# A change to a kernel

A Trainium2 kernel in raw Bass. Each change is traced through the code before it is run; then its result is given, and at the end why.

## The inputs

From the reference program:

~~~python
kernel_name = 'mk_adaln_ffn_d2_seqx_r8_968af3'
~~~

The reference program's inputs, by name, type and shape:

~~~text
x: float32 [32, 128, 128]
cond_512: float32 [32, 64]
L0_cond_weight: float32 [128, 128]
L0_cond_bias: float32 [128]
L0_cond_affine_w: float32 [128, 64]
L0_cond_affine_b: float32 [128]
L0_ffn_Wg: float32 [128, 8]
L0_ffn_W1: float32 [8, 128, 176]
L0_ffn_W2: float32 [8, 128, 176]
L0_ffn_W3: float32 [8, 176, 128]
L0_ffn_Ws1: float32 [128, 352]
L0_ffn_Ws2: float32 [128, 352]
L0_ffn_Ws3: float32 [352, 128]
L1_cond_down_project: float32 [128, 32]
L1_cond_down_gamma: float32 [64, 32]
L1_cond_down_beta: float32 [64, 32]
L1_cond_up_project: float32 [32, 128]
L1_cond_up_gamma: float32 [64, 128]
L1_cond_up_beta: float32 [64, 128]
L1_ffn_ln1_g: float32 [128]
L1_ffn_ln1_b: float32 [128]
L1_ffn_w_qkv: float32 [128, 384]
L1_ffn_b_qkv: float32 [384]
L1_ffn_w_o: float32 [128, 128]
L1_ffn_b_o: float32 [128]
L1_ffn_ln2_g: float32 [128]
L1_ffn_ln2_b: float32 [128]
L1_ffn_gate_w: float32 [128, 8]
L1_ffn_gate_b: float32 [8]
L1_ffn_W1: float32 [8, 128, 512]
L1_ffn_b1: float32 [8, 512]
L1_ffn_W2: float32 [8, 512, 128]
L1_ffn_b2: float32 [8, 128]
~~~

## The kernel

This version passes the check below. Parts that the changes do not touch are left out, as marked.

~~~python
from contextlib import ExitStack
import numpy as np
import concourse.bass as bass
from concourse import mybir
F32 = mybir.dt.float32
F32R = mybir.dt.float32r
BF16 = mybir.dt.bfloat16
U32 = mybir.dt.uint32
I32 = mybir.dt.int32
ALU = mybir.AluOpType
ACT = mybir.ActivationFunctionType
AX_X = mybir.AxisListType.X
P = 128
SEQS = 32
TOK = SEQS * P
GT = 4
GROUPS = SEQS // GT
GW = GT * P
E = 8
TOPK = 2
COND = 64
SLOTS = 256
REGION = TOK + SLOTS
ETILES = TOK * TOPK // SLOTS + E
MAXT = TOK // SLOTS
ROW = P + 1
# ... lines 27 to 34 left out
EPS = 1e-5
# ... lines 36 to 48 left out
V_BIAS, V_AFFB, V_LN1G, V_LN1B, V_LN2G, V_LN2B, V_BQ, V_BK = range(8)
R_BV, R_BO, R_GB = 0, P, 2 * P
# ... lines 51 to 68 left out
def rounds(engine, total, unroll, head=0, tail=0):
    for n in range(head):
        yield n, n % unroll, n // unroll
    with engine.Fori(0, (total - head - tail) // unroll) as i:
        for u in range(unroll):
            yield i * unroll + (head + u), u, i + head // unroll
    for n in range(total - tail, total):
        yield n, n % unroll, n // unroll
def first(n):
    return isinstance(n, int) and n == 0
def is_last(n, total):
    return isinstance(n, int) and n == total - 1
def wait(engine, sem, value):
    if not (isinstance(value, int) and value <= 0):
        engine.wait_ge(sem, value)
def hold(m, engine, sem, value):
    wait(engine, sem, value)
    if not isinstance(value, int):
        engine.sem_inc(m.passed, 1)
class Chain:
    def __init__(self, m, engine, sem, per=0):
        self.m = m
        self.engine, self.sem, self.per, self.base, self.count = engine, sem, per, 0, 0
    def begin(self, n):
        self.base, self.count = n * self.per, 0
    def __call__(self, instruction):
        self.count += 1
        instruction.then_inc(self.sem, 1)
        hold(self.m, self.engine, self.sem, self.base + self.count)
def late(n, ahead=2):
    return isinstance(n, int) and n >= GROUPS - ahead
def bc(ap, *shape):
    return ap.to_broadcast(list(shape))
class Machine:
    def __init__(self, nc, ctx):
        self.nc, self.ctx = nc, ctx
    def sb(self, name, shape, dt=F32, ctx=None):
        return (ctx or self.ctx).enter_context(self.nc.sbuf_tensor(name, shape, dt))
    def ps(self, name, shape, ctx, dt=F32):
        return ctx.enter_context(self.nc.psum_tensor(name, shape, dt))
    def sem(self, name):
        return self.ctx.enter_context(self.nc.semaphore(name))
    def sems(self, *names):
        return [self.sem(n) for n in names]
# ... lines 113 to 115 left out
    m.X = m.sb("X", [P, SEQS, P])
    m.X3 = m.sb("X3", [P, SEQS, P])
    m.V = m.sb("V", [P, SEQS, P])
    m.const = m.sb("const", [P, C_END])
    m.vec = m.sb("vec", [P, 8])
    m.rows = m.sb("rows", [P, R_END])
    m.tri = m.sb("tri", [P, P], BF16)
    m.ones = m.sb("ones", [P, P], BF16)
    m.ident = m.const[:, C_ID:C_ID + P]
# ... lines 125 to 128 left out
    m.tail = m.sb("tail", [P, 2 * E, 2, ROW])
# ... lines 130 to 137 left out
    m.gate = m.sb("gate", [P, E])
    m.late_ld, m.gb_in = m.sems("late_ld", "gb_in")
    m.xbuf = nc.dram_tensor("dispatch_rows", (E * REGION + E * SLOTS, ROW), F32, kind="Internal").ap()
# ... lines 141 to 146 left out
    sb = lambda n, s: m.sb(n, s, ctx=ctx)
    return (sb("xT", [P, TOK]), sb("WT", [P, P]), sb("IG0", [P, P + E]), sb("Ws1", [P, HS]), sb("Ws2", [P, HS]),
            sb("Ws3", [P, 3, P]), m.sem("first_ld"), m.sem("rest_ld"), m.sem("x_ld"))
def setup(m, d, loads):
    nc = m.nc
    xT, WT, IG, Ws1, Ws2, Ws3, first_ld, rest_ld, x_ld = loads
    with ExitStack() as ctx:
# ... lines 154 to 159 left out
        root, guess = m.sb("root", [P, SEQS], ctx=ctx), m.sb("guess", [P, SEQS], ctx=ctx)
        gbrow = m.sb("gbrow", [SEQS, 2 * DOWN + 2 * P], ctx=ctx)
        ps = m.ps("ps_setup", [P, 3, 512], ctx)
        (loaded, styled, squared, pe_st, pe_dc, pe_gb, gb_copied, summed, rooted, gb_out, cleared, newton) = m.sems(
            "loaded", "styled", "squared", "pe_st", "pe_dc", "pe_gb", "gb_copied", "summed", "rooted", "gb_out",
            "set_cleared", "newton")
        with nc.Block() as block:
# ... lines 167 to 187 left out
            def _(pool):
                nc.gpsimd.memset(m.ones[:], 1.0)
                nc.gpsimd.memset(m.tail[:], 0.0).then_inc(cleared, 1)
            @block.tensor
            def _(pe):
                pe.wait_ge(loaded, 16 * 6)
                nc.tensor.matmul(ps[:, 0, 0:SEQS], affT[:], condT[:], start=True, stop=True).then_inc(pe_st, 1)
                nc.tensor.matmul(ps[0:SEQS, 1, 0:2 * DOWN + 2 * P], condT[:], gb[:], start=True,
                                 stop=True).then_inc(pe_gb, 1)
                pe.wait_ge(squared, 2)
                nc.tensor.matmul(ps[:, 2, 0:SEQS], sq[:], ssq[:], start=True, stop=True).then_inc(pe_dc, 1)
            @block.scalar
            def _(act):
                act.wait_ge(gb_copied, 1)
                act.dma_start(m.gb_dram, gbrow[:]).then_inc(gb_out, 16)
                act.wait_ge(summed, 1)
                nc.scalar.activation(root[:], dsum[:], ACT.Sqrt).then_inc(rooted, 1)
                act.wait_ge(gb_out, 16)
                act.dma_start(m.gbD[:], m.gb_dram[:, 0:2 * DOWN].unsqueeze(0).to_broadcast(
                    [P, SEQS, 2 * DOWN])).then_inc(m.gb_in, 16)
            @block.vector
            def _(dve):
                c = Chain(m, dve, newton)
                dve.wait_ge(loaded, 16 * 6)
                nc.vector.tensor_tensor(sq[:], WT[:], WT[:], ALU.mult).then_inc(squared, 1)
                dve.wait_ge(pe_st, 1)
                nc.vector.tensor_scalar(m.styles[:], ps[:, 0, 0:SEQS], float(1 / np.sqrt(COND)),
                                        m.vec[:, V_AFFB:V_AFFB + 1], ALU.mult, ALU.add).then_inc(styled, 1)
                dve.wait_ge(pe_gb, 1)
                nc.vector.tensor_copy(gbrow[:], ps[0:SEQS, 1, 0:2 * DOWN + 2 * P]).then_inc(gb_copied, 1)
                dve.wait_ge(styled, 1)
                nc.vector.tensor_tensor(ssq[:], m.styles[:], m.styles[:], ALU.mult).then_inc(squared, 1)
# ... lines 220 to 222 left out
                nc.vector.tensor_scalar(dsum[:], ps[:, 2, 0:SEQS], 1e-8, None, ALU.add).then_inc(summed, 1)
# ... lines 224 to 227 left out
                dve.wait_ge(rooted, 1)
# ... lines 229 to 233 left out
ROUTE_LINKS = 5
class Router:
    def __init__(self, m, ctx, tag, bias):
        self.m, self.bias = m, bias
        self.logits = [m.sb(f"logits{tag}{b}", [P, GT, E], ctx=ctx) for b in range(2)]
# ... lines 239 to 242 left out
        self.prod = [m.sb(f"prod{tag}{b}", [P, GT, TOPK, E], ctx=ctx) for b in range(2)]
        self.index = [m.sb(f"index{tag}{b}", [P, GT * TOPK], U32, ctx=ctx) for b in range(2)]
        self.hot = [m.sb(f"hot{tag}{b}", [P, GT, TOPK, E], ctx=ctx) for b in range(2)]
        self.row = [m.sb(f"row{tag}{b}", [P, GT, TOPK, ROW], ctx=ctx) for b in range(2)]
        (self.link, self.got, self.masked, self.ranked,
# ... lines 248 to 265 stand in the diff
    chain(ins)
    for t in range(GT):
        ins = nc.vector.max_index(r.choice[b][:, t, :], r.best[b][:, t, :], r.logits[b][:, t, :])
    chain(ins)
    nc.vector.tensor_tensor(m.diff[:, tiles], r.best[b][:, :, 1], r.best[b][:, :, 0], ALU.subtract)
# ... lines 271 to 273 left out
    nc.vector.tensor_tensor(r.mask[b][:], r.hot[b][:, :, 0, :], r.hot[b][:, :, 1, :], ALU.add).then_inc(r.masked, 1)
def route_rank(r, pe, n, b, rank):
    m, nc = r.m, r.m.nc
    pe.wait_ge(r.masked, n + 1)
    wait(pe, r.indexed, n)
    for t in range(GT + 1):
        out = rank[:, t * E:(t + 1) * E]
        for u in range(min(t + 1, GT)):
            ins = nc.tensor.matmul(out, m.tri[:] if u == t else m.ones[:], r.mask[b][:, u, :],
                                   start=(u == 0), stop=(u == min(t, GT - 1)), skip_group_check=True)
    ins.then_inc(r.ranked, 1)
def route_index(r, dve, chain, n, b, i, rank):
# ... lines 286 to 290 left out
    nc.vector.tensor_tensor(m.base[:, 0:E], m.base[:, 0:E], rank[:, GT * E:(GT + 1) * E], ALU.add)
    chain(nc.vector.tensor_tensor(r.prod[b][:], r.hot[b][:],
                                  bc(r.slot[b][:].unsqueeze(2), P, GT, TOPK, E), ALU.mult))
    hold(m, dve, r.scattered[b], r.sends * i)
    nc.vector.tensor_copy(r.row[b][:, :, :, P:].bitcast(U32), m.ids[:, tiles, :].unsqueeze(3))
# ... lines 296 to 317 stand in the diff
    with ExitStack() as ctx:
        sb = lambda name, shape: m.sb(name + tag, shape, ctx=ctx)
# ... lines 320 to 326 left out
        link, ended, tabled, exped, tails, spare = m.sems(*(s + tag for s in (
# ... lines 328 to 332 left out
        def fill(engine, experts):
            engine.wait_ge(ended, 1)
            for e in experts:
                at = engine.value_load(m.table[0:1, 2 * ETILES + e:2 * ETILES + e + 1],
# ... lines 337 to 339 left out
        with nc.Block() as block:
            @block.scalar
            def _(act):
                nc.scalar.activation(ex[:], m.diff[:], ACT.Exp).then_inc(exped, 1)
                fill(act, range(E // 2, E))
            @block.sync
            def _(sp):
                sp.dma_start(m.xbuf[E * REGION:].rearrange("(e a p) c -> p e a c", a=2, p=P), m.tail[:, E:]
                             ).then_inc(spare, 16)
                fill(sp, range(E // 2))
                sp.wait_ge(tails, 16 * E)
                sp.wait_ge(spare, 16)
            @block.vector
            def _(dve):
# ... lines 354 to 375 left out
                with nc.allow_low_precision(reason="whole numbers below 2^24"):
                    v.tensor_reduce(m.table[:, ETILES:2 * ETILES], val2[:], AX_X, ALU.add).then_inc(tabled, 1)
# ... lines 378 to 383 left out
def layer0(m, loads):
# ... lines 385 to 387 left out
    with ExitStack() as ctx:
        sb = lambda n, s, dt=F32: m.sb(n, s, dt, ctx)
        xm = [sb(f"xm{b}", [P, GT, P]) for b in range(2)]
        y = [sb(f"y{b}", [P, GW]) for b in range(2)]
        xf = [sb(f"xf{b}", [P, GW]) for b in range(2)]
        s = [sb(f"s{q}", [P, GW]) for q in range(2)]
        h = [[sb(f"h{b}{k}", [P, GW]) for k in range(3)] for b in range(2)]
        psY = m.ps("psY", [P, 512], ctx)
        psN = m.ps("psN", [P, 2, 512], ctx)
# ... lines 397 to 402 stand in the diff
         added) = m.sems("scaled", "projected", "biased", "clipped", "nat0", "nat_copied0",
                         "up_a", "up_b", "silu", "gated", "down", "added")
        with nc.Block() as block:
            @block.gpsimd
            def _(pool):
                for n, b, _ in rounds(pool, GROUPS, 2):
                    route_scatter(r, pool, n, b, nat_copied)
                for b in range(2):
                    pool.wait_ge(r.scattered[b], r.sends * GROUPS // 2)
            @block.vector
            def _(dve):
                chain = Chain(m, dve, r.link, ROUTE_LINKS)
                def scale(n, b):
                    wait(dve, projected, n - 1)
                    nc.vector.tensor_tensor(
                        xm[b][:], xT[:, bass.ds(n * GW, GW)].rearrange("p (s t) -> p s t", s=GT),
                        bc(m.styles[:, bass.ds(n * GT, GT)].unsqueeze(2), P, GT, P), ALU.mult).then_inc(scaled, 1)
# ... lines 420 to 423 left out
                def add(n):
                    mine = bass.ds(n * GT, GT)
                    dve.wait_ge(down, n + 1)
                    nc.vector.tensor_tensor(m.X[:, mine, :], m.X[:, mine, :], psO[:].rearrange("p (s c) -> p s c", s=GT),
                                            ALU.add).then_inc(added, 1)
                def gate(n, b, k):
# ... lines 430 to 433 left out
                    nc.vector.tensor_tensor(h[b][k][0:MS[k], :], psB[0:MS[k], q, :], s[q][0:MS[k], :],
                                            ALU.mult).then_inc(gated, 1)
                dve.wait_ge(first_ld, FIRST_LOADS)
                scale(0, 0)
# ... lines 438 to 444 stand in the diff
                    gate(n, b, 1)
                    route_index(r, dve, chain, n, b, i, rank)
                    if not is_last(n, GROUPS):
# ... lines 448 to 456 left out
            def _(act):
                def bias(n, b):
                    act.wait_ge(projected, n + 1)
                    wait(act, clipped, n - 1)
                    for t in range(GT):
                        ins = nc.scalar.activation(y[b][:, t * P:(t + 1) * P], psY[:, t * P:(t + 1) * P], ACT.Identity,
                                                   bias=m.vec[:, V_BIAS:V_BIAS + 1],
                                                   scale=m.dcoef[:, bass.ds(n * GT + t, 1)])
                    ins.then_inc(biased, 1)
                act.wait_ge(first_ld, FIRST_LOADS)
                bias(0, 0)
# ... lines 468 to 474 stand in the diff
                        wait(act, gated, c - 1)
                        nc.scalar.activation(s[q][0:MS[k], :], psA[0:MS[k], q, :], ACT.Silu).then_inc(silu, 1)
                        if k == 1 and not is_last(n, GROUPS):
                            bias(n + 1, 1 - b)
            @block.tensor
            def _(pe):
                def project(n, b):
                    pe.wait_ge(scaled, n + 1)
                    wait(pe, biased, n)
                    nc.tensor.matmul(psY[:], WT[:], xm[b][:].rearrange("p s t -> p (s t)"),
                                     start=True, stop=True).then_inc(projected, 1)
# ... lines 486 to 493 left out
                def natural(n, b):
                    pe.wait_ge(clipped, n + 1)
                    wait(pe, nat_copied, n)
                    for t in range(GT):
                        w = (t % 2) * (P + E)
                        ins = nc.tensor.matmul(psN[:, t // 2, w:w + P + E], xf[b][:, t * P:(t + 1) * P], IG[:],
                                               start=True, stop=True, skip_group_check=True)
                    ins.then_inc(nat, 1)
# ... lines 502 to 505 left out
                for n, b, _ in rounds(pe, GROUPS, 2, head=2, tail=2):
# ... lines 507 to 517 left out
                    for t in range(GT):
                        for k in range(3):
                            ins = nc.tensor.matmul(psO[:, t * P:(t + 1) * P], h[b][k][0:MS[k], t * P:(t + 1) * P],
                                                   Ws3[0:MS[k], k, :], start=(k == 0), stop=(k == 2),
                                                   skip_group_check=True)
# ... lines 523 to 531 left out
        ins = m.nc.tensor.transpose(psT[:, q, a * P:(a + 1) * P], xs[b][:, a, 0:P], m.ident)
# ... lines 533 to 549 left out
        sb = lambda n, s, dt=F32: m.sb(n, s, dt, ctx)
# ... lines 551 to 564 left out
        (turned, copied, up_a, up_b, silu, gated, down, evac) = m.sems(
            "e0_turned", "e0_copied", "e0_up_a", "e0_up_b", "e0_silu", "e0_gated", "e0_down", "e0_evac")
# ... lines 567 to 641 left out
            def _(pool):
                for n, b, i in rounds(pool, ETILES, EB, head=EB):
                    send_rows(m, pool, n, b, evac, out, to, st)
                for b in range(EB):
                    pool.wait_ge(st[b], 32 * (ETILES // EB))
# ... lines 647 to 653 left out
        rows = [m.sb(f"fr{b}", [P, GT, TOPK, P], F32, ctx) for b in range(2)]
        part = [m.sb(f"fp{b}", [P, GT, P], F32, ctx) for b in range(2)]
        res = [m.sb(f"fo{b}", [P, GT, P], F32, ctx) for b in range(2)]
        halfway, summed = m.sems("f_halfway", "f_summed")
# ... lines 658 to 661 left out
            def _(sp):
                for n, b, i in rounds(sp, GROUPS, 2, head=2):
                    fetch_rows(m, sp, n, b, rows, came, summed, n - 1)
            @block.vector
            def _(dve):
                for n, b, i in rounds(dve, GROUPS, 2, head=2):
                    dve.wait_ge(came[b], 16 * (i + 1))
                    weighted(m, n, part[b], rows[b], 0, m.X[:, bass.ds(n * GT, GT), :]).then_inc(halfway, 1)
                    dve.wait_ge(halfway, n + 1)
                    wait(dve, stored[b], 16 * i)
                    weighted(m, n, res[b], rows[b], 1, part[b][:]).then_inc(summed, 1)
            @block.scalar
            def _(act):
                for n, b, i in rounds(act, GROUPS, 2, head=2):
                    hold(m, act, summed, n + 1)
                    act.dma_start(out[bass.ds(n * GT, GT)].rearrange("s p c -> p s c"), res[b][:]).then_inc(stored[b], 16)
                for b in range(2):
                    act.wait_ge(stored[b], 16 * (GROUPS // 2))
PRE_LINKS = 3
def pre_attention(m, d):
    nc = m.nc
    with ExitStack() as ctx:
        sb = lambda n, s, dt=F32: m.sb(n, s, dt, ctx)
        two = lambda n, s, dt=F32: [m.sb(f"{n}{b}", s, dt, ctx) for b in range(2)]
        rows = two("gr", [P, GT, TOPK, P])
        part = two("part", [P, GT, P])
# ... lines 688 to 693 left out
        stats = two("stats", [P, GT, 6])
        mv = two("mv", [P, GT, 2])
        var, std, rstd = two("var", [P, GT]), two("std", [P, GT]), two("rstd", [P, GT])
        norm = two("norm", [P, GT, P])
        hT = two("hT", [P, GW])
        qk = two("qk", [P, 4, GW], F32R)
        psX, psD, psU = m.ps("psX", [P, 512], ctx), m.ps("psD", [P, 512], ctx), m.ps("psU", [P, 512], ctx)
        psH, psV = m.ps("psH", [P, 512], ctx), m.ps("psV", [P, 512], ctx)
# ... lines 702 to 712 left out
        with nc.Block() as block:
# ... lines 714 to 793 left out
            def _(act):
# ... lines 795 to 803 left out
                for n, b, i in rounds(act, GROUPS, 2, head=2, tail=2):
# ... lines 805 to 813 left out
                    for w, ready in ((0, q_done), (1, k_done)):
                        act.wait_ge(ready, n + 1)
                        nc.scalar.activation(qk[b][:, 2 * w, :], psQK[:, w, :], ACT.Identity,
                                             bias=m.vec[:, V_BQ + w:V_BQ + w + 1]).then_inc(high, 1)
            @block.tensor
            def _(pe):
# ... lines 820 to 840 left out
                for n, b, i in rounds(pe, GROUPS, 2, head=2, tail=2):
                    if not is_last(n, GROUPS):
                        early(n + 1, 1 - b)
                    pe.wait_ge(normed, n + 1)
                    wait(pe, hT_done, n)
# ... lines 846 to 848 left out
                    pe.wait_ge(hT_done, n + 1)
# ... lines 850 to 860 left out
        ins = m.nc.vector.scalar_tensor_tensor(
            out=out[:, t, :], in0=rows[:, t, k, :],
            scalar=m.pw[:, bass.ds(n * GT + t, 1), k:k + 1].rearrange("p a k -> p (a k)"),
            in1=plus[:, t, :], op0=ALU.mult, op1=ALU.add)
    return ins
def layernorm(m, dve, chain, n, at, stats, mv, var, var_done, std, sqrted, rstd, norm, used, normed):
    nc = m.nc
    for t in range(GT):
        ins = nc.vector.bn_stats(stats[:, t, :], at(t))
    chain(ins)
    for t in range(GT):
        ins = nc.vector.bn_aggr(mv[:, t, :], stats[:, t, :])
    chain(ins)
    nc.vector.tensor_scalar(var[:], mv[:, :, 1], EPS, None, ALU.add).then_inc(var_done, 1)
    dve.wait_ge(sqrted, n + 1)
    chain(nc.vector.reciprocal(rstd[:], std[:]))
    wait(dve, used, n - 1)
    for t in range(GT):
        ins = nc.vector.tensor_scalar(norm[:, t, :], at(t), mv[:, t, 0:1], rstd[:, t:t + 1], ALU.subtract, ALU.mult)
# ... lines 880 to 885 stand in the diff
    nc = m.nc
    with ExitStack() as ctx:
        sb = lambda n, s, dt=F32: m.sb(n, s, dt, ctx)
        two = lambda n, s, dt=F32: [m.sb(f"{n}{b}", s, dt, ctx) for b in range(2)]
# ... lines 890 to 902 left out
        psM, psW = m.ps("psM", [P, 512], ctx), m.ps("psW", [P, 512], ctx)
        psO = m.ps("psAO", [P, 2, 512], ctx)
        (cleared, made, qm_done, km_pool, km_act, vb_done, scored, maxed, link, parted, turned, mxT_done, shifted,
         exped, mixed, divided, projected, kept) = m.sems(
# ... lines 907 to 912 stand in the diff
        with nc.Block() as block:
            @block.sync
            def _(sp):
                for n, b, i in rounds(sp, PAIRS, 2, head=2):
                    hold(m, sp, shifted, 8 * (n - 1))
                    hold(m, sp, qm_done, 2 * (n - 1))
                    hold(m, sp, km_pool, 2 * (n - 1))
                    hold(m, sp, km_act, 2 * (n - 1))
                    for side, parts in ((qp[b], (0, 1, 0)), (kp[b], (2, 2, 3))):
                        for r, a in enumerate(parts):
                            sp.dma_start(side[32 * r:32 * r + 32].bitcast(F32),
                                         m.qk_dram[a, :, bass.ds(n * PAIR, PAIR)].rearrange("(g r) t -> r g t", g=HG)
# ... lines 925 to 930 stand in the diff
                pool.wait_ge(cleared, 2)
                def mask_k(s, u, i):
# ... lines 933 to 940 left out
                def spread_v(s, p):
                    wait(pool, mixed, s - 1)
                    for g in range(HG):
                        v = vb[p][:, 4 * g:4 * g + 4, :]
                        diag = bass.AP(v.tensor, v.offset, [list(v.ap[0]), [40, 4], [1, 8]])
# ... lines 946 to 956 stand in the diff
                    p = u % 2
                    for g in range(HG):
# ... lines 959 to 963 left out
                    wait(dve, turned, s - 1)
                    x = xm[p][:]
                    hi, lo = (bass.AP(x.tensor, x.offset + w, [list(x.ap[0]), [32, 4], [130, 4]]) for w in range(2))
                    nc.vector.tensor_copy(hi.bitcast(F32R), mneg[p][:]).then_inc(link, 1)
                    dve.wait_ge(link, s + 1)
                    nc.vector.tensor_tensor(lo, mneg[p][:], hi, ALU.subtract).then_inc(parted, 1)
# ... lines 970 to 978 left out
                def divide(s, u):
# ... lines 980 to 984 left out
                    nc.vector.tensor_tensor(oT[p][:], psO[:, p, 0:P], rec[p][:], ALU.mult).then_inc(divided, 1)
                def keep(s, u):
                    dve.wait_ge(projected, s + 1)
                    x3 = m.X3[:, bass.ds(s, 1), :].rearrange("p a c -> p (a c)")
                    nc.vector.tensor_tensor(x3, psW[:, 0:P], x3, ALU.add).then_inc(kept, 1)
                dve.wait_ge(cleared, 2)
                for g in range(HG):
# ... lines 992 to 1010 stand in the diff
                    act.wait_ge(turned, s + 1)
                    wait(act, shifted, 4 * (s - 1))
                    nc.scalar.activation(mxT[u % 2][:], psM[:], ACT.Copy).then_inc(mxT_done, 1)
                def mask_k(s, u, i):
# ... lines 1015 to 1018 left out
                    for j in range(KM_POOL, 4):
                        ins = nc.scalar.activation(km[p][:, :, j, :], kp[b][:, :, tok(u)].bitcast(F32), ACT.Copy,
                                                   scale=mask(j))
                    ins.then_inc(km_act, 1)
# ... lines 1023 to 1039 stand in the diff
                    p, b = u % 2, u // 2
                    wait(pe, maxed, 4 * s + g - 1)
                    nc.tensor.matmul(ps1[:, g % 2, :], qp[b][:, g, tok(u)], km[p][:, g].rearrange("p j k -> p (j k)"),
# ... lines 1043 to 1050 left out
                def turn_max(s, u):
                    pe.wait_ge(parted, s + 1)
                    wait(pe, mxT_done, s)
                    for j in range(4):
                        ins = nc.tensor.transpose(psM[:, j * P:(j + 1) * P], xm[u % 2][:, j, :], m.ident)
                    ins.then_inc(turned, 1)
                def mix(s, u):
# ... lines 1058 to 1061 left out
                    for j in range(4):
                        for g in range(HG):
                            nc.tensor.matmul(psO[32 * g:32 * g + 32, p, 0:P], vb[p][:, 4 * g + j, :],
                                             prob[p][:, g, j * P:(j + 1) * P], start=(j == 0), stop=(j == 3),
                                             skip_group_check=True)
                def total(s, u):
                    p = u % 2
                    for j in range(4):
                        for g in range(HG):
                            ins = nc.tensor.matmul(psO[32 * g:32 * g + 32, p, P:2 * P],
                                                   m.const[:, C_ONESB + 32 * j:C_ONESB + 32 * j + 32],
                                                   prob[p][:, g, j * P:(j + 1) * P], start=(j == 0), stop=(j == 3),
                                                   skip_group_check=True)
                    ins.then_inc(mixed, 1)
                def project(s, u):
                    pe.wait_ge(divided, s + 1)
                    wait(pe, kept, s)
                    nc.tensor.matmul(psW[:, 0:P], oT[u % 2][:], m.wo[:], start=True, stop=True).then_inc(projected, 1)
# ... lines 1080 to 1082 left out
                    pe.wait_ge(km_pool, s + 1)
                    pe.wait_ge(km_act, s + 1)
                ready(0, 0, 0)
# ... lines 1086 to 1094 stand in the diff
                        if more:
                            score(*nxt, g)
                        if g == 0:
# ... lines 1098 to 1107 stand in the diff
                        total(s - 1, u - 1)
                project(SEQS - 3, 1)
# ... lines 1110 to 1203 stand in the diff
    with ExitStack() as ctx:
        sb = lambda n, s, dt=F32: m.sb(n, s, dt, ctx)
        wb = [sb(f"wb{b}", [P, 2 * WIDE + KT1]) for b in range(EB)]
# ... lines 1207 to 1217 left out
        turned, copied, up_a, up_b, relu_a, relu_b, down, evac = m.sems(
            "e1_turned", "e1_copied", "e1_up_a", "e1_up_b", "e1_relu_a", "e1_relu_b", "e1_down", "e1_evac")
        with nc.Block() as block:
            @block.sync
            def _(sp):
                for n, b, i in rounds(sp, ETILES, EB, head=EB):
                    e = sp.value_load(m.table[0:1, bass.ds(n, 1)], min_val=0, max_val=E - 1)
                    row = sp.value_load(m.table[0:1, bass.ds(n + ETILES, 1)], min_val=0, max_val=E * REGION + (E - 1) * SLOTS)
                    hold(m, sp, down, n - EB + 1)
                    hold(m, sp, copied, n - EB + 1)
                    hold(m, sp, evac, n - EB + 1)
                    sp.dma_start(xs[b][:], m.xbuf[bass.ds(row, SLOTS), :].rearrange("(a p) c -> p a c", p=P)
                                 ).then_inc(ld[b], 16)
                    sp.dma_start(wb[b][:], d["W1b"][bass.ds(e, 1)].rearrange("e p h -> (e p) h")).then_inc(ld[b], 16)
                    sp.dma_start(b2[b][:], d["b2"][bass.ds(e, 1)].to_broadcast([P, P])).then_inc(ld[b], 16)
            @block.tensor
            def _(pe):
                def up(n, b):
                    q = b % 2
                    pe.wait_ge(copied, n + 1)
# ... lines 1238 to 1263 left out
            def _(dve):
                def leave(n, b, i):
                    dve.wait_ge(down, n + 1)
                    wait(dve, st[b], 32 * i)
                    nc.vector.tensor_tensor(out[b][:], psO[:, b % 2, 0:SLOTS].rearrange("p (a c) -> p a c", a=2),
                                            bc(b2[b][:].unsqueeze(1), P, 2, P), ALU.add).then_inc(evac, 1)
# ... lines 1270 to 1286 left out
            def _(pool):
                for n, b, i in rounds(pool, ETILES, EB, head=EB):
                    send_rows(m, pool, n, b, evac, out, to, st)
                for b in range(EB):
                    pool.wait_ge(st[b], 32 * 2 * past)
            @block.scalar
            def _(act):
                for n, b, i in rounds(act, ETILES, EB, head=EB):
                    q = b % 2
                    act.wait_ge(up_a, n + 1)
                    wait(act, down, n - 1)
                    for a in range(2):
                        nc.scalar.activation(h[q][:, a, :], psA[:, 2 * q, a * SLOTS:(a + 1) * SLOTS], ACT.Relu,
                                             bias=wb[b][:, 2 * WIDE + a:2 * WIDE + a + 1]).then_inc(relu_a, 1)
def build(nc, d, out):
    with ExitStack() as ctx:
# ... lines 1303 to 1306 left out
            setup(m, d, loads)
            layer0(m, loads)
        tile_table(m, "0")
# ... lines 1310 to 1316 stand in the diff
def laid_out(a):
    x = np.ascontiguousarray(a["x"]).reshape(TOK, P)
# ... lines 1319 to 1322 left out
    vec = [a["L0_cond_bias"], a["L0_cond_affine_b"], a["L1_ffn_ln1_g"], a["L1_ffn_ln1_b"], a["L1_ffn_ln2_g"],
# ... lines 1324 to 1349 left out
~~~

## The check

Each version is built for the chip and then run in the instruction-level simulator with its race detector on. The run must end, and the outputs must be finite and agree with the reference within bounds. A version can fail by a data race, a semaphore race, a deadlock, NaN or inf, wrong values, a read of memory that it has not written, or a refusal by the build. The simulator fills memory that was never written with NaN and refuses most reads of bytes that still belong to an earlier tile.

## Change 1, to the kernel above

~~~diff
--- before.py
+++ after.py
@@ -248,18 +248,21 @@
          self.indexed) = m.sems(*(f"{s}{tag}" for s in ("rt_link", "rt_got", "rt_masked", "rt_ranked", "rt_indexed")))
         self.scattered = m.sems(f"rt_scattered{tag}_0", f"rt_scattered{tag}_1")
         self.sends = 16 * GT * TOPK
-def route_choose(r, dve, chain, n, b, nat, nat_ready):
+def route_logits(r, dve, n, b, nat, nat_ready):
+    nc = r.m.nc
+    dve.wait_ge(nat_ready, n + 1)
+    for a in range(2):
+        lg = r.logits[b][:, 2 * a:2 * a + 2, :]
+        src = nat[a].rearrange("p (c w) -> p c w", c=2)[:, :, P:P + E]
+        if r.bias is None:
+            ins = nc.vector.tensor_copy(lg, src)
+        else:
+            ins = nc.vector.tensor_tensor(lg, src, bc(r.bias.unsqueeze(1), P, 2, E), ALU.add)
+    ins.then_inc(r.got, 1)
+def route_choose(r, dve, chain, n, b):
     m, nc = r.m, r.m.nc
     tiles = bass.ds(n * GT, GT)
     chain.begin(n)
-    dve.wait_ge(nat_ready, n + 1)
-    lg = r.logits[b][:].rearrange("p (a c) e -> p a c e", a=2)
-    src = nat[:, :, 0:2 * (P + E)].rearrange("p a (c w) -> p a c w", c=2)[:, :, :, P:P + E]
-    if r.bias is None:
-        ins = nc.vector.tensor_copy(lg, src)
-    else:
-        ins = nc.vector.tensor_tensor(lg, src, bc(r.bias.unsqueeze(1).unsqueeze(1), P, 2, 2, E), ALU.add)
-    ins.then_inc(r.got, 1)
     hold(m, dve, r.got, n + 1)
     for t in range(GT):
         ins = nc.vector.max(r.best[b][:, t, :], r.logits[b][:, t, :])
@@ -296,22 +299,20 @@
     with nc.allow_low_precision(reason="whole numbers below 2^24"):
         nc.vector.tensor_reduce(r.index[b][:].rearrange("p (t k) -> p t k", t=GT), r.prod[b][:], AX_X, ALU.add
                                 ).then_inc(r.indexed, 1)
-def route_rows(r, b, nat, copied):
-    for k in range(TOPK):
-        ins = r.m.nc.scalar.activation(
-            r.row[b][:, :, k, 0:P].rearrange("p (a c) w -> p a c w", a=2),
-            nat[:, :, 0:2 * (P + E)].rearrange("p a (c w) -> p a c w", c=2)[:, :, :, 0:P], ACT.Copy)
+def route_rows(r, b, nat, copied, copies=TOPK):
+    for a in range(2):
+        for k in range(copies):
+            ins = r.m.nc.scalar.activation(r.row[b][:, 2 * a:2 * a + 2, k, 0:P],
+                                           nat[a].rearrange("p (c w) -> p c w", c=2)[:, :, 0:P], ACT.Copy)
     ins.then_inc(copied, 1)
-def route_scatter(r, pool, n, b, rows_ready):
+def route_scatter(r, pool, n, b, rows_ready, part=range(GT * TOPK)):
     m = r.m
     pool.wait_ge(r.indexed, n + 1)
     hold(m, pool, rows_ready, n + 1)
-    for t in range(GT):
-        for k in range(TOPK):
-            c = t * TOPK + k
-            pool.indirect_dma_start(
-                out=m.xbuf, out_offset=bass.IndirectOffsetOnAxis(ap=r.index[b][:, c:c + 1], axis=0),
-                in_=r.row[b][:, t, k, :], in_offset=None).then_inc(r.scattered[b], 16)
+    for c in part:
+        pool.indirect_dma_start(
+            out=m.xbuf, out_offset=bass.IndirectOffsetOnAxis(ap=r.index[b][:, c:c + 1], axis=0),
+            in_=r.row[b][:, c // TOPK, c % TOPK, :], in_offset=None).then_inc(r.scattered[b], 16)
 def tile_table(m, tag):
     nc = m.nc
     E1 = E + 1
@@ -397,6 +398,7 @@
         psO = m.ps("psO", [P, 512], ctx)
         psA = m.ps("psA", [P, 2, 512], ctx)
         psB = m.ps("psB", [P, 2, 512], ctx)
+        natural_banks = [psN[:, a, 0:2 * (P + E)] for a in range(2)]
         rank = psO[:, 0:(GT + 1) * E]
         r = Router(m, ctx, "0", None)
         (scaled, projected, biased, clipped, nat, nat_copied, up_a, up_b, silu, gated, down,
@@ -438,7 +440,8 @@
                 scale(1, 1)
                 clip(0, 0)
                 for n, b, i in rounds(dve, GROUPS, 2, head=2, tail=2):
-                    route_choose(r, dve, chain, n, b, psN, nat)
+                    route_logits(r, dve, n, b, natural_banks, nat)
+                    route_choose(r, dve, chain, n, b)
                     if not first(n):
                         add(n - 1)
                     gate(n, b, 0)
@@ -468,7 +471,7 @@
                 for n, b, i in rounds(act, GROUPS, 2, head=2, tail=2):
                     act.wait_ge(r.got, n + 1)
                     wait(act, r.scattered[b], r.sends * i)
-                    route_rows(r, b, psN, nat_copied)
+                    route_rows(r, b, natural_banks, nat_copied)
                     for k in range(3):
                         c, q = 3 * n + k, (3 * b + k) % 2
                         act.wait_ge(up_a, c + 1)
@@ -880,6 +883,89 @@
     ins.then_inc(normed, 1)
 PAIR = 2 * P
 KM_POOL = 1
+LAST_GROUPS = ((GROUPS - 2, 1, 0), (GROUPS - 1, 0, GROUPS - 2))
+class Post:
+    def __init__(self, m, ctx, bank_a, bank_b):
+        self.m, self.bank_a, self.bank_b = m, bank_a, bank_b
+        sb = lambda n, s, dt=F32: m.sb(n, s, dt, ctx)
+        self.stats, self.mv = sb("stats2", [P, GT, 6]), sb("mv2", [P, GT, 2])
+        self.var, self.rstd, self.minus_half = sb("var2", [P, GT]), sb("rstd2", [P, GT]), sb("minus_half", [P, GT])
+        self.norm = sb("norm2", [P, GT, P])
+        self.hT = sb("h2T", [P, GW])
+        self.router = Router(m, ctx, "1", m.rows[:, R_GB:R_GB + E])
+        self.natural_banks = [bank_a[:, 0:2 * (P + E)], bank_b[:, 0:2 * (P + E)]]
+        self.rank_out = bank_a[:, 0:(GT + 1) * E]
+        (self.link, self.var_done, self.rooted, self.normed, self.turned, self.hT_done, self.nat, self.nat_copied,
+         self.rows_done) = m.sems("q_link", "q_var", "q_rooted", "q_normed", "q_turned", "q_hT", "q_nat",
+                                  "q_nat_copied", "q_rows")
+    def chains(self, dve):
+        self.ln = Chain(self.m, dve, self.link, 2)
+        self.choices = Chain(self.m, dve, self.router.link, ROUTE_LINKS)
+    def stream(self, n, t):
+        return self.m.X3[:, bass.ds(n * GT + t, 1), :].rearrange("p a c -> p (a c)")
+    def measure(self, dve, n, kept):
+        v = self.m.nc.vector
+        self.ln.begin(n)
+        hold(self.m, dve, kept, GT * (n + 1))
+        for t in range(GT):
+            ins = v.bn_stats(self.stats[:, t, :], self.stream(n, t))
+        self.ln(ins)
+        for t in range(GT):
+            ins = v.bn_aggr(self.mv[:, t, :], self.stats[:, t, :])
+        self.ln(ins)
+        wait(dve, self.rooted, n)
+        v.tensor_scalar(self.var[:], self.mv[:, :, 1], EPS, None, ALU.add).then_inc(self.var_done, 1)
+    def root(self, pool, n):
+        pool.wait_ge(self.var_done, n + 1)
+        wait(pool, self.normed, n)
+        self.m.nc.gpsimd.tensor_tensor(self.rstd[:], self.var[:], self.minus_half[:], ALU.pow).then_inc(self.rooted, 1)
+    def normalise(self, dve, n):
+        dve.wait_ge(self.rooted, n + 1)
+        wait(dve, self.turned, n)
+        for t in range(GT):
+            ins = self.m.nc.vector.tensor_scalar(self.norm[:, t, :], self.stream(n, t), self.mv[:, t, 0:1],
+                                                 self.rstd[:, t:t + 1], ALU.subtract, ALU.mult)
+        ins.then_inc(self.normed, 1)
+    def turn(self, pe, n):
+        pe.wait_ge(self.normed, n + 1)
+        for t in range(GT):
+            ins = self.m.nc.tensor.transpose(self.bank_b[:, t * P:(t + 1) * P], self.norm[:, t, :], self.m.ident)
+        ins.then_inc(self.turned, 1)
+    def scale(self, act, n):
+        act.wait_ge(self.turned, n + 1)
+        wait(act, self.nat, n)
+        self.m.nc.scalar.activation(self.hT[:], self.bank_b[:], ACT.Identity, bias=self.m.vec[:, V_LN2B:V_LN2B + 1],
+                                    scale=self.m.vec[:, V_LN2G:V_LN2G + 1]).then_inc(self.hT_done, 1)
+    def natural(self, pe, n):
+        pe.wait_ge(self.hT_done, n + 1)
+        for t in range(GT):
+            w = (t % 2) * (P + E)
+            for part, rhs in ((slice(w, w + P), self.m.ident), (slice(w + P, w + P + E), self.m.gate[:])):
+                ins = self.m.nc.tensor.matmul(self.natural_banks[t // 2][:, part], self.hT[:, t * P:(t + 1) * P], rhs,
+                                              start=True, stop=True, skip_group_check=True)
+        ins.then_inc(self.nat, 1)
+    def logits(self, dve, n, b):
+        route_logits(self.router, dve, n, b, self.natural_banks, self.nat)
+    def rows(self, act, n, b, i):
+        act.wait_ge(self.router.got, n + 1)
+        wait(act, self.router.scattered[b], self.router.sends * i)
+        route_rows(self.router, b, self.natural_banks, self.nat_copied, copies=1)
+    def rows_again(self, act, n, b):
+        row = self.router.row[b]
+        act.wait_ge(self.nat_copied, n + 1)
+        self.m.nc.scalar.activation(row[:, :, 1, 0:P], row[:, :, 0, 0:P], ACT.Copy).then_inc(self.rows_done, 1)
+    def choose(self, dve, n, b):
+        m, mine = self.m, bass.ds(n * GT, GT)
+        route_choose(self.router, dve, self.choices, n, b)
+        m.nc.vector.tensor_tensor(m.X[:, mine, :], m.X[:, mine, :], m.X3[:, mine, :], ALU.add)
+    def rank(self, pe, n, b):
+        route_rank(self.router, pe, n, b, self.rank_out)
+    def index(self, dve, n, b, i):
+        route_index(self.router, dve, self.choices, n, b, i, self.rank_out)
+    def scatter(self, pool, n, b, part=range(GT * TOPK)):
+        route_scatter(self.router, pool, n, b, self.rows_done, part)
+def due(n):
+    return not isinstance(n, int) or n >= 0
 def soon(s, behind=2):
     return isinstance(s, int) and s < behind
 def attention(m, d):
@@ -907,6 +993,7 @@
             "a_cleared", "a_made", "a_qm", "a_km_pool", "a_km_act", "a_vb", "a_scored", "a_maxed", "a_link", "a_parted",
             "a_turned", "a_mxT", "a_shifted", "a_exped", "a_mixed", "a_divided", "a_projected", "a_kept")
         pair_in = m.sems("a_pair0", "a_pair1")
+        post = Post(m, ctx, psW, psM)
         mask = lambda j: m.const[0:96, C_MASK + j:C_MASK + j + 1]
         tok = lambda s4: slice((s4 % 2) * P, (s4 % 2 + 1) * P)
         PAIRS = SEQS // 2
@@ -925,6 +1012,7 @@
                                          ).then_inc(pair_in[b], 16)
             @block.gpsimd
             def _(pool):
+                nc.gpsimd.memset(post.minus_half[:], -0.5)
                 for b in range(2):
                     nc.gpsimd.memset(vb[b][:], 0.0)
                     nc.gpsimd.memset(xm[b][:], 0.0).then_inc(cleared, 1)
@@ -946,11 +1034,23 @@
                         ins = nc.gpsimd.tensor_copy(diag, m.V[:, bass.ds(s, 1), 32 * g:32 * g + 32].rearrange(
                             "p a (j e) -> p (a j) e", j=4))
                     ins.then_inc(vb_done, 1)
-                for s, u, i in rounds(pool, SEQS, 4, head=4):
+                parts = [range(0, 3), range(3, 5), range(5, 8), None]
+                for s, u, i in rounds(pool, SEQS, GT, head=3 * GT):
                     mask_k(s, u, i)
+                    if u == 1 and due(i - 2):
+                        post.root(pool, i - 2)
+                    if u < 3 and due(i - 3):
+                        post.scatter(pool, i - 3, 0, parts[u])
                     if not first(s):
                         spread_v(s - 1, (u - 1) % 2)
                 spread_v(SEQS - 1, 1)
+                post.root(pool, GROUPS - 2)
+                post.scatter(pool, GROUPS - 3, 0)
+                post.root(pool, GROUPS - 1)
+                post.scatter(pool, GROUPS - 2, 1)
+                post.scatter(pool, GROUPS - 1, 0)
+                pool.wait_ge(post.router.scattered[0], post.router.sends * (GROUPS - 1))
+                pool.wait_ge(post.router.scattered[1], post.router.sends)
             @block.vector
             def _(dve):
                 def maxima(s, u, i):
@@ -992,19 +1092,40 @@
                     ins = nc.vector.tensor_copy(selr[:, g, :], bc(m.const[:, C_SEL + g:C_SEL + g + 1], P, P))
                 mask_q(0, 0, 0)
                 maxima(0, 0, 0)
-                for s, u, i in rounds(dve, SEQS, 4, head=4, tail=4):
+                post.chains(dve)
+                for s, u, i in rounds(dve, SEQS, GT, head=3 * GT, tail=GT):
                     nxt = (s + 1, (u + 1) % 4, i + (u + 1) // 4)
+                    if u == 2 and due(i - 2):
+                        post.logits(dve, i - 2, 0)
                     if not is_last(s, SEQS):
                         maxima(*nxt)
+                    if u == 3 and due(i - 2):
+                        post.index(dve, i - 2, 0, i - 2)
+                    if not is_last(s, SEQS):
                         mask_q(*nxt)
                     if not soon(s):
                         divide(s - 2, u)
                     if not soon(s, 3):
                         keep(s - 3, u)
+                    if u == 0 and due(i - 2):
+                        post.normalise(dve, i - 2)
+                    if u == 2 and due(i - 2):
+                        post.choose(dve, i - 2, 0)
+                    if u == 3 and due(i - 1):
+                        post.measure(dve, i - 1, kept)
+                post.normalise(dve, GROUPS - 2)
                 divide(SEQS - 2, 0)
                 divide(SEQS - 1, 1)
                 for s in range(SEQS - 3, SEQS):
                     keep(s, s)
+                for n, b, i in LAST_GROUPS:
+                    if is_last(n, GROUPS):
+                        post.normalise(dve, n)
+                    else:
+                        post.measure(dve, n + 1, kept)
+                    post.logits(dve, n, b)
+                    post.choose(dve, n, b)
+                    post.index(dve, n, b, i)
             @block.scalar
             def _(act):
                 def copy_max(s, u):
@@ -1023,17 +1144,27 @@
                 mask_k(0, 0, 0)
                 mask_k(1, 1, 0)
                 copy_max(0, 0)
-                for s, u, i in rounds(act, SEQS, 4, head=4, tail=4):
+                for s, u, i in rounds(act, SEQS, GT, head=3 * GT, tail=GT):
                     p = u % 2
+                    if u == 2 and due(i - 2):
+                        post.rows(act, i - 2, 0, i - 2)
                     wait(act, mixed, s - 1)
                     for g in range(HG):
                         act.wait_ge(shifted, 4 * s + g + 1)
                         nc.scalar.activation(prob[p][:, g, :], ps2[:, g % 2, :], ACT.Exp, scale=ATT_SCALE
                                              ).then_inc(exped, 1)
+                    if u == 1 and due(i - 2):
+                        post.scale(act, i - 2)
                     if not (isinstance(s, int) and s >= SEQS - 2):
                         mask_k(s + 2, (u + 2) % 4, i + (u + 2) // 4)
                     if not is_last(s, SEQS):
                         copy_max(s + 1, u + 1)
+                    if u == 2 and due(i - 2):
+                        post.rows_again(act, i - 2, 0)
+                for n, b, i in LAST_GROUPS:
+                    post.scale(act, n)
+                    post.rows(act, n, b, i)
+                    post.rows_again(act, n, b)
             @block.tensor
             def _(pe):
                 def score(s, u, i, g):
@@ -1086,9 +1217,13 @@
                 for g in range(HG):
                     score(0, 0, 0, g)
                 turn_max(0, 0)
-                for s, u, i in rounds(pe, SEQS, 4, head=4, tail=4):
+                for s, u, i in rounds(pe, SEQS, GT, head=3 * GT, tail=GT):
                     nxt = (s + 1, (u + 1) % 4, i + (u + 1) // 4)
                     more = not is_last(s, SEQS)
+                    if u == 2 and due(i - 2):
+                        pe.wait_ge(kept, s - 3)
+                        pe.wait_ge(mxT_done, s + 1)
+                        post.natural(pe, i - 2)
                     if more:
                         ready(*nxt)
                     for g in range(HG):
@@ -1098,10 +1233,22 @@
                             pe.wait_ge(qm_done, s + 1)
                             pe.wait_ge(mxT_done, s + 1)
                         shift(s, u, g)
-                    if not soon(s, 3):
+                    if u == 1 and due(i - 2):
+                        post.turn(pe, i - 2)
+                    if u == 2 and due(i - 2):
+                        pe.wait_ge(post.nat_copied, i - 1)
+                    if u == 3 and due(i - 2):
+                        pe.wait_ge(kept, s - 3)
+                        post.rank(pe, i - 2, 0)
+                    elif not soon(s, 3):
                         project(s - 3, u + 1)
                     if not first(s):
                         mix(s - 1, u - 1)
+                    if u == 3 and due(i - 2):
+                        pe.wait_ge(post.router.indexed, i - 1)
+                        project(s - 3, u + 1)
+                    if u == 1 and due(i - 2):
+                        pe.wait_ge(post.hT_done, i - 1)
                     if more:
                         turn_max(s + 1, u + 1)
                     if not first(s):
@@ -1110,94 +1257,18 @@
                 mix(SEQS - 1, 1)
                 total(SEQS - 1, 1)
                 project(SEQS - 2, 0)
+                post.turn(pe, GROUPS - 2)
                 project(SEQS - 1, 1)
-def post_attention(m, d):
-    nc = m.nc
-    with ExitStack() as ctx:
-        two = lambda n, s, dt=F32: [m.sb(f"{n}{b}", s, dt, ctx) for b in range(2)]
-        stats = two("stats2", [P, GT, 6])
-        mv = two("mv2", [P, GT, 2])
-        var, std, rstd = two("var2", [P, GT]), two("std2", [P, GT]), two("rstd2", [P, GT])
-        norm = two("norm2", [P, GT, P])
-        hT = two("h2T", [P, GW])
-        psH = m.ps("psH2", [P, 512], ctx)
-        psN = m.ps("psN2", [P, 2, 512], ctx)
-        psR = m.ps("psR2", [P, 512], ctx)
-        rank = psR[:, 0:(GT + 1) * E]
-        r = Router(m, ctx, "1", m.rows[:, R_GB:R_GB + E])
-        link, var_done, sqrted, normed, turned, hT_done, nat, nat_copied, summed = m.sems(
-            "q_link", "q_var", "q_sqrted", "q_normed", "q_turned", "q_hT", "q_nat", "q_nat_copied", "q_summed")
-        with nc.Block() as block:
-            @block.gpsimd
-            def _(pool):
-                for n, b, i in rounds(pool, GROUPS, 2):
-                    route_scatter(r, pool, n, b, nat_copied)
-                for b in range(2):
-                    pool.wait_ge(r.scattered[b], r.sends * GROUPS // 2)
-            @block.vector
-            def _(dve):
-                chain = Chain(m, dve, r.link, ROUTE_LINKS)
-                ln = Chain(m, dve, link, 3)
-                def normalise(n, b):
-                    ln.begin(n)
-                    at = lambda t: m.X3[:, bass.ds(n * GT + t, 1), :].rearrange("p a c -> p (a c)")
-                    layernorm(m, dve, ln, n, at, stats[b], mv[b], var[b], var_done, std[b], sqrted, rstd[b], norm[b],
-                              turned, normed)
-                normalise(0, 0)
-                normalise(1, 1)
-                for n, b, i in rounds(dve, GROUPS, 2, head=2, tail=2):
-                    route_choose(r, dve, chain, n, b, psN, nat)
-                    mine = bass.ds(n * GT, GT)
-                    nc.vector.tensor_tensor(m.X[:, mine, :], m.X[:, mine, :], m.X3[:, mine, :], ALU.add)
-                    route_index(r, dve, chain, n, b, i, rank)
-                    if not late(n):
-                        normalise(n + 2, b)
-            @block.scalar
-            def _(act):
-                def root(n, b):
-                    act.wait_ge(var_done, n + 1)
-                    nc.scalar.activation(std[b][:], var[b][:], ACT.Sqrt).then_inc(sqrted, 1)
-                def scale(n, b):
-                    act.wait_ge(turned, n + 1)
-                    wait(act, nat, n - 1)
-                    nc.scalar.activation(hT[b][:], psH[:], ACT.Identity, bias=m.vec[:, V_LN2B:V_LN2B + 1],
-                                         scale=m.vec[:, V_LN2G:V_LN2G + 1]).then_inc(hT_done, 1)
-                root(0, 0)
-                root(1, 1)
-                scale(0, 0)
-                for n, b, i in rounds(act, GROUPS, 2, head=2, tail=2):
-                    if not is_last(n, GROUPS):
-                        scale(n + 1, 1 - b)
-                    act.wait_ge(r.got, n + 1)
-                    wait(act, r.scattered[b], r.sends * i)
-                    route_rows(r, b, psN, nat_copied)
-                    if not late(n):
-                        root(n + 2, b)
-            @block.tensor
-            def _(pe):
-                def turn(n, b):
-                    pe.wait_ge(normed, n + 1)
-                    wait(pe, hT_done, n)
-                    for t in range(GT):
-                        ins = nc.tensor.transpose(psH[:, t * P:(t + 1) * P], norm[b][:, t, :], m.ident)
-                    ins.then_inc(turned, 1)
-                def natural(n, b):
-                    pe.wait_ge(hT_done, n + 1)
-                    wait(pe, nat_copied, n)
-                    for t in range(GT):
-                        w = (t % 2) * (P + E)
-                        for part, rhs in ((slice(w, w + P), m.ident), (slice(w + P, w + P + E), m.gate[:])):
-                            ins = nc.tensor.matmul(psN[:, t // 2, part], hT[b][:, t * P:(t + 1) * P], rhs,
-                                                   start=True, stop=True, skip_group_check=True)
-                    ins.then_inc(nat, 1)
-                turn(0, 0)
-                natural(0, 0)
-                for n, b, i in rounds(pe, GROUPS, 2, head=2, tail=2):
-                    if not is_last(n, GROUPS):
-                        turn(n + 1, 1 - b)
-                    route_rank(r, pe, n, b, rank)
-                    if not is_last(n, GROUPS):
-                        natural(n + 1, 1 - b)
+                pe.wait_ge(kept, SEQS)
+                for n, b, i in LAST_GROUPS:
+                    if not is_last(n, GROUPS - 1):
+                        pe.wait_ge(post.nat_copied, n)
+                        pe.wait_ge(post.router.indexed, n)
+                        post.turn(pe, n)
+                        pe.wait_ge(post.hT_done, n + 1)
+                    post.natural(pe, n)
+                    pe.wait_ge(post.nat_copied, n + 1)
+                    post.rank(pe, n, b)
 def experts1(m, d):
     nc = m.nc
     WIDE = KT1 * P
@@ -1310,7 +1381,6 @@
         experts0(m, d)
         pre_attention(m, d)
         attention(m, d)
-        post_attention(m, d)
         tile_table(m, "1")
         experts1(m, d)
         finish(m, d, out)
~~~

### Trace

1. The hunks, in order.
- Router: `route_choose` is split into `route_logits` (two copies or adds, one per PSUM bank, `got` on the second) and `route_choose`. `route_rows` takes a list of banks and `copies`. `route_scatter` takes `part`.
- layer0: `natural_banks` are two slices of `psN`, passed to `route_logits` and `route_rows`.
- New class `Post`: single stats2, mv2, var2, rstd2, minus_half, norm2 and h2T, a Router "1", banks `psW` (a) and `psM` (b), nine q_ semaphores, `due`, `LAST_GROUPS`.
- attention: `post` is built. Pool gains a memset, `root`, the scatter parts and an epilogue. Vector gains logits, index, normalise, choose and measure. Scalar gains rows, scale and rows_again. Tensor gains natural, turn, rank and waits. Heads become 12, and tails stay 4 except on Pool, which has none.
- `post_attention` and its call are removed.

2. layer0. `psN[:, a, 0:272]` viewed as (c=2, w=136) puts logits at 128:136, as PE's `w = (t % 2) * (P + E)` writes them. Tile 2a+c goes to `logits[b][:, 2a:2a+2]`. Scalar waits `got`, incremented by the second copy, and `nat_copied` comes with the last of four row copies. `part` defaults to 0..7, and c//2, c%2 equal the old t, k. The values are the same as before.

3. Trip numbers. `rounds(…, 32, 4, head=12, tail=4)` gives i=0,1,2, then four trips with i=3..6, then i=7. Pool has five trips, i=3..7. Vector's `measure(i-1)` covers groups 0..6. Normalise, choose, index, rows, turn and rank (`i-2`) cover 0..5. Pool roots cover 0..5 and scatters (`i-3`) 0..4. The epilogues add measure 7, root 6 and 7, scatter 5, 6 and 7, and everything for 6 and 7. No group is missed or doubled.

4. Layer-norm inputs. At s=4i+3, keep(s-3) has raised `kept` to 4i+1 and `measure(i-1)` needs 4i. For i=1, s=7, `kept` is 5 and sequences 0..3 are final. The chain has two links per group, matching `Chain(…, 2)`. `var` is overwritten after `rooted >= n`, `rstd` after `normed >= n`, `norm` after `turned >= n`, and hT after `nat >= n`. `mv` of group n+1 is written on Vector behind the chain's wait for bn_stats of that group, which was issued after normalise(n) on that same queue, which the Trainium skill's PSUM page calls strict FIFO. Single buffers therefore suffice.

5. `minus_half` has no increment of its own; is it ordered before `root`? The memset precedes the `cleared` memsets on Pool, and Pool waits `cleared, 2` before its loop. Each core reads only the partitions it wrote itself, so the GPSIMD page's cross-core warning does not apply. The operands of `pow` are all SBUF, fp32, [P,4], so PSUM is not involved. The Trainium skill does not say whether Pool's tensor_tensor takes `pow`; this remains a small build or value risk.

6. Does normalise(i-2) at Vector s=4i block against Pool's root at s=4i+1? Pool must first do mask_k(4i+1), which Vector's earlier maxima(4i+1) already required through score(4i+1). Before that, at s=4i, Pool does scatter(i-3) part 0, needing index(i-3) from Vector s=4i-1, and spread_v(4i-1), needing `mixed >= 4i-2`, which PE gives at s=4i-2. Nothing there waits on Vector's s=4i normalise. No cycle.

7. Bank b (`psM`) at u=1, s=4i+1. PE's shift has waited `mxT_done >= s+1`, so copy_max(s) is finished before `turn` writes all 512 columns. Scalar's scale comes after exp(s), whose shifts precede `turn`. PE waits `hT_done >= i-1` before turn_max(s+1), and Scalar's copy_max(s+1) follows scale. No overlap and no cycle.

8. Banks a and b at u=2, s=4i+2 (i=2: s=10). PE waits `kept >= 7`. Project(6) was at PE s=9 and keep(6) at Vector s=9, which gives 7. It waits `mxT_done >= 11`, and copy_max(10) is done at Scalar s=9. Natural(0) then writes 272 columns of each bank. Vector's logits come first in its trip, Scalar's rows wait `got`, and PE waits `nat_copied >= 1` before project(7) and turn_max(11). Since `nat_copied` follows `got`, both readers are finished. Would Scalar stall shifts for ever? Its rows need `nat` (already issued by PE) and `scattered[0] >= 128*(i-2)`. The last part for group i-3 is at Pool s=4i+2 after mask_k(4i+2), needing older scores; the prior spread_v(4i) needs `mixed >= 4i-1`, reached at PE s=4i-1. It is free to run.

9. Bank a at u=3, s=4i+3 (s=11). Rank needs `kept >= 8`: project(7) is at PE s=10 and keep(7) at Vector s=10. `masked` comes from choose at Vector s=10. Index sits between maxima(12) and mask_q(12). PE reaches rank after scores(12), fed by those maxima, and shifts(11), fed by mask_q(11) from s=10. PE then mixes 10, waits `indexed >= 1`, and only then does project(8) overwrite bank a. divide(8) was at Vector s=10. keep(8) follows index. The `elif` skips the early project, so it runs once.

10. Router reuse with b=0 every trip. `mask[0]` is rewritten by choose(n) after index(n-1) waited `ranked`. `index[0]` and the id column are written after `hold(… scattered[b], r.sends * i)` with i=n, all earlier sends. Row data: rows wait the same value, rows_again waits `nat_copied` and gives `rows_done`, the scatter's wait. Parts 0:3, 3:5 and 5:8 make eight sends of 16, so 128 per group.

11. Epilogue. Pool: root 6 (`var_done` 7 from s=31), scatter 5, root 7, scatter 6 with b=1, scatter 7 with b=0. Vector: normalise 6, divides, keeps to 32, measure 7 (`rooted` 7), logits, choose and index 6; then normalise 7 (`rooted` 8, `turned` 7). Index(7,0,6) needs 6*128 on `scattered[0]`, met by scatter 5, which precedes root 7. PE: turn(6) after mxT_done 32, then project 31, `kept` 32, natural 6, rank 6, then turn 7 after `nat_copied` 7 and `indexed` 7. `is_last(6, 7)` skips the second turn of 6. Final Pool waits are 7*128 and 1*128, the exact totals.

12. Space and leftovers. Post uses no new PSUM: ps1, ps2 and psO two banks each, psM and psW one, which is eight. SBUF growth is about 4 KiB for norm and hT plus about 10 KiB for the router. The attention total cannot be formed from the printed lines, but X, X3, V and tail take about 64 KiB of some 208. Waits on `gate` and `rows` loads are in left-out lines; the removed block printed none, so they lie in an earlier block or in attention's omitted lines. Nothing printed in attention touches `xbuf` or `m.X` besides Post, so the moved scatter and the X add meet no printed access.

13. Forecast. The riskiest new access is natural's write over `psW` and `psM` between project/keep and turn_max/copy_max; `pe.wait_ge(kept, s - 3)`, `mxT_done` before it and `nat_copied` after it close it. No fault was found on any traced trip; what remains is the legality of `pow` and the unseen lines. The version is expected to pass.

Verdict before the run: it passes the check (chance of passing: 84 in 100).

### Result

The version passed the check.

## Why change 1 passed

A near version deadlocked:

~~~text
DeadlockException: Deadlock detected!
simulate(): machine quiescent with 14 timeline(s) still parked — deadlock:
  Core 0: PE waits for DVE, DVE waits for PE.
  The program has branches, so an instruction said to be still to come may never run.
  Core 0: PE is stuck at I-7495 (Matmult, kernel.py:932): q_normed (Sem227) is 6 and must be >= 7. DVE I-5415 (TensorScalarPtr, kernel.py:926) would add 1, but comes 5 instructions after I-5409, where DVE is stuck; 1 more instruction would add to it.
[cut]
~~~

From that version to this one:

~~~diff
--- before.py
+++ after.py
@@ -1114,4 +1114,5 @@
                     if u == 3 and due(i - 1):
                         post.measure(dve, i - 1, kept)
+                post.normalise(dve, GROUPS - 2)
                 divide(SEQS - 2, 0)
                 divide(SEQS - 1, 1)
@@ -1119,6 +1120,7 @@
                     keep(s, s)
                 for n, b, i in LAST_GROUPS:
-                    post.normalise(dve, n)
-                    if not is_last(n, GROUPS):
+                    if is_last(n, GROUPS):
+                        post.normalise(dve, n)
+                    else:
                         post.measure(dve, n + 1, kept)
                     post.logits(dve, n, b)
~~~

The tightest place is the end of `attention`. PE runs `project(SEQS - 2, 0)`, then `post.turn(pe, GROUPS - 2)`, and only then `project(SEQS - 1, 1)`. `turn` waits for `normed` to reach 7, so Vector must issue `normalise` of group 6 before anything that needs the last projection.

The near version put it after the `keep` loop. There `keep(31, 31)` waits for `projected` to reach 32, which only `project(SEQS - 1, 1)` gives, and PE was already waiting in `turn`. The message shows PE with `q_normed` at 6 where 7 is needed, and the adding Vector instruction I-5415 five instructions past I-5409, where DVE is stuck. I-5409 is likely the last `keep`; the message does not name its semaphore.

The passing line `post.normalise(dve, GROUPS - 2)` stands before `divide(SEQS - 2, 0)`. Its own wait, `rooted` at 7, depends on `measure` of group 6 at s = 31 and on Pool's `root`, which follows `spread_v(SEQS - 1, 1)`. That needs `mixed` at 30, given at PE s = 30. None of these needs the last projection. `normalise` of group 7 correctly stays in the loop, after `measure` of group 7.

The deciding rule comes from the code: each engine meets its waits in program order, so two queues must not each wait for something behind the other's wait.

The trace in hindsight. The forecast was right. Step 11 lists the epilogue in its true order, with `rooted` 7, `turned` 7 and totals of 7*128 and 1*128. It never states why `normalise` 6 must precede the keeps, and that is the cycle the near version met. Step 6 tests the matching wait only for the steady trips, and steps 8 and 9 close the bank reuse.

Step 5 left `pow` on Pool open; the build and the simulated values settle it for this check, while a chip run is not run. Step 10's `ranked` wait lies in left-out lines, as do parts of step 12: the load waits and the bank and space totals. The pass settles those for the simulator.

To carry over. When a stage is merged into another engine loop, walk the peeled epilogue of both queues together. For each wait, check that the instruction meeting it does not stand behind a wait on something the first queue issues later.
